# Projecting the destination rows of the first fourteen tiles before the source rows arrive, in the second graph layer

A Trainium2 kernel in raw Bass, reviewed for correctness before it was run.

## The reference

~~~python
import numpy as np
import jax
import jax.numpy as jnp
def _softmax(x, axis=-1):
    return jax.nn.softmax(x, axis=axis)
def _gelu(x):
    return jax.nn.gelu(x, approximate=True)
def _silu(x):
    return jax.nn.silu(x)
def _sigmoid(x):
    return jax.nn.sigmoid(x)
def _layernorm(x, axis=-1, eps=1e-05):
    m = jnp.mean(x, axis=axis, keepdims=True)
    v = jnp.var(x, axis=axis, keepdims=True)
    return (x - m) / jnp.sqrt(v + eps)
def _scatter_add(tgt, idx, src, axis=0):
    return tgt.at[idx].add(src)
def _segment_sum(src, seg, n):
    return jax.ops.segment_sum(src, seg, n)
kernel_name = 'mk_gnn_resnorm_d2_gnn_r8_7746ac'
def setup_inputs(seed: int=0):
    np.random.seed(seed)
    _w = jnp.asarray
    def _rec_inputs():
        import jax
        import jax.numpy as jnp
        _gk = jax.random.key(seed)
        x = -0.0002117 + 1 * jax.random.normal(jax.random.fold_in(_gk, 1), (12500, 256), jnp.float32)
        src = jax.random.randint(jax.random.fold_in(_gk, 2), (200000,), 0, 12500, jnp.int32)
        dst = jax.random.randint(jax.random.fold_in(_gk, 3), (200000,), 0, 12500, jnp.int32)
        _o = jnp.argsort(dst, stable=True)
        src = src[_o]
        dst = dst[_o]
        return (x, src, dst)
    x, src, dst = _rec_inputs()
    def _L0_gnn_setup():
        import jax, jax.numpy as jnp
        import numpy as np
        N, D_DIM, K, R = (12500, 256, 4, 16)
        E_RAND = 200000
        ETA, LAM, C = (0.5, 0.1, 0.5)
        key = jax.random.key(seed)
        k1, k2, k3, k4 = jax.random.split(key, 4)
        Z = jax.random.normal(k1, (N, D_DIM), jnp.float32)
        U = jax.random.normal(k2, (K, D_DIM, R), jnp.float32) / np.float32(np.sqrt(D_DIM))
        Dmat = jax.random.normal(k3, (D_DIM, D_DIM), jnp.float32) / np.float32(np.sqrt(D_DIM))
        head_w = jnp.ones((K,), jnp.float32) / K
        rnd = jax.random.randint(k4, (2, E_RAND), 0, N)
        loops = jnp.stack([jnp.arange(N), jnp.arange(N)])
        edge_index = jnp.concatenate([rnd, loops], axis=1)
        return {'Z': Z, 'U': U, 'Dmat': Dmat, 'head_w': head_w, 'edge_index': edge_index}
    _L0_gnn_all = _L0_gnn_setup()
    _L0_gnn_in = {k: v for k, v in _L0_gnn_all.items() if k in ('U', 'Dmat', 'head_w')}
    del _L0_gnn_all
    def _L1_gnn_setup():
        import jax, jax.numpy as jnp
        import numpy as np
        N, IN_CH, HEADS, OUT_CH, E = (6250, 256, 4, 64, 100000)
        key = jax.random.key(seed)
        k1, k2, k3, k4, k5 = jax.random.split(key, 5)
        x = jax.random.normal(k1, (N, IN_CH), dtype=jnp.float32)
        edge_index = jax.random.randint(k2, (2, E), 0, N, dtype=jnp.int64)
        bw = float(np.sqrt(6.0 / (IN_CH + HEADS * OUT_CH)))
        ba = float(np.sqrt(6.0 / (HEADS + OUT_CH)))
        weight = jax.random.uniform(k3, (IN_CH, HEADS * OUT_CH), jnp.float32, -bw, bw)
        attn_l = jax.random.uniform(k4, (HEADS, OUT_CH), jnp.float32, -ba, ba)
        attn_r = jax.random.uniform(k5, (HEADS, OUT_CH), jnp.float32, -ba, ba)
        return {'x': x, 'edge_index': edge_index, 'weight': weight, 'attn_l': attn_l, 'attn_r': attn_r}
    _L1_gnn_all = _L1_gnn_setup()
    _L1_gnn_in = {k: v for k, v in _L1_gnn_all.items() if k in ('weight', 'attn_l', 'attn_r')}
    del _L1_gnn_all
    return {'x': x, 'src': src, 'dst': dst, 'L0_gnn_U': _L0_gnn_in['U'], 'L0_gnn_Dmat': _L0_gnn_in['Dmat'], 'L0_gnn_head_w': _L0_gnn_in['head_w'], 'L1_gnn_weight': _L1_gnn_in['weight'], 'L1_gnn_attn_l': _L1_gnn_in['attn_l'], 'L1_gnn_attn_r': _L1_gnn_in['attn_r']}
def reference(x, src, dst, L0_gnn_U, L0_gnn_Dmat, L0_gnn_head_w, L1_gnn_weight, L1_gnn_attn_l, L1_gnn_attn_r):
    import jax
    import jax.numpy as jnp
    def _L0_gnn_ref(Z, U, Dmat, head_w, edge_index):
        import jax, jax.numpy as jnp
        import numpy as np
        N, D_DIM, K, R = (12500, 256, 4, 16)
        E_RAND = 200000
        ETA, LAM, C = (0.5, 0.1, 0.5)
        src, dst = (edge_index[0], edge_index[1])
        scale = np.float32(np.sqrt(R))
        ZU = jnp.einsum('nd,kdr->knr', Z, U)
        zs = ZU[:, src, :]
        zd = ZU[:, dst, :]
        logits = (zs * zd).sum(-1) / scale
        seg_max = jax.vmap(lambda l: jax.ops.segment_max(l, dst, num_segments=N))(logits)
        exp_l = jnp.exp(logits - seg_max[:, dst])
        seg_sum = jax.vmap(lambda e: jax.ops.segment_sum(e, dst, num_segments=N))(exp_l)
        alpha = exp_l / (seg_sum[:, dst] + 1e-16)
        weighted = alpha[..., None] * zs
        agg = jax.vmap(lambda w_: jax.ops.segment_sum(w_, dst, num_segments=N))(weighted)
        w = jax.nn.softmax(head_w)
        ssa = jnp.einsum('k,knr,kdr->nd', w, agg, U)
        Z_half = (1.0 - C) * Z + C * ssa
        DZ = Z_half @ Dmat.T
        residual = Z_half - DZ @ Dmat
        grad_step = Z_half + ETA * (residual @ Dmat)
        return jax.nn.relu(grad_step - ETA * LAM)
    def _L1_gnn_ref(x, edge_index, weight, attn_l, attn_r):
        import jax, jax.numpy as jnp
        import numpy as np
        N, IN_CH, HEADS, OUT_CH, E = (6250, 256, 4, 64, 100000)
        heads, out_ch = attn_l.shape
        n = x.shape[0]
        xt = jnp.matmul(x, weight).reshape(-1, heads, out_ch)
        row, col = (edge_index[0], edge_index[1])
        alpha_l = jnp.einsum('ehd,hd->eh', xt[row], attn_l)
        alpha_r = jnp.einsum('ehd,hd->eh', xt[col], attn_r)
        alpha = jax.nn.softmax(jax.nn.leaky_relu(alpha_l + alpha_r, 0.01), axis=1)
        tmp = jnp.einsum('nh,nhd->nd', alpha[:n], xt[col[:n]])
        out = jnp.broadcast_to(tmp[:, None, :], (n, heads, out_ch))
        return out.reshape(n, heads * out_ch)
    edge_index = jnp.stack([src, dst])
    x = _layernorm(x + _L0_gnn_ref(x, L0_gnn_U, L0_gnn_Dmat, L0_gnn_head_w, edge_index), axis=-1)
    x = _layernorm(x + _L1_gnn_ref(x, edge_index, L1_gnn_weight, L1_gnn_attn_l, L1_gnn_attn_r), axis=-1)
    return x
_drawn_inputs = setup_inputs
def setup_inputs(seed=0):
    import zlib
    import numpy as np
    out = dict(_drawn_inputs(seed))
    spreads = {'L0_gnn_head_w': (0.25, 0.6)}
    factors = {'L0_gnn_U': 2.913}
    for name, (base, spread) in spreads.items():
        noise = np.random.default_rng([zlib.crc32(name.encode()), seed]).standard_normal(out[name].shape)
        drawn = base * np.exp(spread * noise) if base else spread * noise
        out[name] = jnp.asarray(drawn.astype(out[name].dtype))
    for name, factor in factors.items():
        out[name] = (out[name] * factor).astype(out[name].dtype)
    return out
~~~

## The kernel before

This version passed the check below.

Parts that the change does not touch are left out, as marked.

~~~python
from contextlib import ExitStack
import numpy as np
import concourse.bass as bass
from concourse import mybir
from concourse.alu_op_type import AluOpType as ALU
F32 = mybir.dt.float32
I32 = mybir.dt.int32
BF16 = mybir.dt.bfloat16
ACT = mybir.ActivationFunctionType
AX_X = mybir.AxisListType.X
P = 128
N = 12500
E = 200000
D = 256
DC = D // P
K, R = 4, 16
KR = K * R
H, O = 4, 64
HO = H * O
NT = -(-N // P)
ET = -(-E // P)
LASTN = N - (NT - 1) * P
B = 32
S = -(-(ET + NT) // P) * P
SG = S // P
NB = S // B
REAL = ET + NT - 1
LAST = REAL - (NB - 1) * B
G = 8
NG = B // G
RING = 4 * G
EG = -(-ET // G)
LAST_EG = ET - (EG - 1) * G
Q = 4
NSPARE = 4
ZP = 3
AW = KR + K
XW = HO + H
WW = XW + H
NEG = -1e30
PAD = P * (NT + 2)
ETA, LAM, EPS = 0.5, 0.1, 1e-5
T7 = 7
NG7 = NT // T7
STORES = LAST // NSPARE
HALVES = ((0, 4), (4, T7))
YT = 2
NY = NT // YT
ADDED_BY_PE = (0, 2, 4, 6)
YB = 4
ROOM = NT * D + 64
GB = 4
WARM = 64
XB = 4
DW = 6
DRING = 7 * DW
L1_GROUPS = tuple((n, n + 7) for n in range(0, NT - 14, 7)) + ((NT - 14, NT - 10), (NT - 10, NT - 6), (NT - 6, NT - 3), (NT - 3, NT))
NL1 = len(L1_GROUPS)
AHEAD = NL1 - 4
CH = 6
SCAN_PARTS = tuple((c, min(c + CH, AW)) for c in range(0, AW, CH))
assert LAST % NSPARE == 0 and NT % YT == 0 and NY == NB - 3 and G == 2 * Q
assert DRING < NT and T7 * 2 + 4 <= DRING
assert NG7 // 2 == 7 and NT % (2 * T7) == 0 and S % (2 * B) == 0 and ET + NT <= S and E % P in (0, 64)
def spread(ap, axis, n):
    shape = list(ap.shape)
    shape[axis] = n
    return ap.broadcast_to(shape)
def top(ap):
    return ap.bitcast(BF16).rearrange("p j (c two) -> p j c two", two=2)[:, :, :, 1]
class Count:
    def __init__(self):
        self.base, self.n, self.i, self.per = 0, 0, None, 0
    def loop(self, i, per):
        self.base, self.n, self.i, self.per = self.base + self.n, 0, i, per
    def end(self, trips):
        assert self.n == self.per, (self.n, self.per)
        self.base, self.n, self.i, self.per = self.base + self.per * trips, 0, None, 0
    def next(self):
        self.n += 1
        return self.base + self.n + (self.i * self.per if self.i is not None else 0)
def program(nc, x, xT, src_rows, dst_rows, u, dmat, head_w, weight, attn_l, attn_r, out):
    ctx = ExitStack()
    with ctx:
        def sb(name, shape, dt=F32):
            return ctx.enter_context(nc.sbuf_tensor(name, shape, dt))
        def sem(name):
            return ctx.enter_context(nc.semaphore(name))
        reset_rows = nc.dram_tensor("reset_rows", (S, P), F32).ap()
        z_table = nc.dram_tensor("z_table", (NT * P, KR), F32).ap()
        xmz_table = nc.dram_tensor("xmz_table", (NT * P, D), F32).ap()
        x1_table = xmz_table
        arena = sb("arena", [P, ROOM])
        at = [0]
        def part(width):
            a = arena[:, at[0]:at[0] + width]
            at[0] += width
# ... lines 98 to 181 left out
        xat = [AW * (B + 1)]
        def xpart(width):
            a = xin_flat[:, xat[0]:xat[0] + width]
            xat[0] += width
# ... lines 186 to 229 left out
        FIRST_ACC = len(drow)
# ... lines 231 to 233 left out
        psum = [ctx.enter_context(nc.psum_tensor(f"bank{i}", [P, 512], F32)) for i in range(8)]
# ... lines 235 to 290 left out
        FULL = E // P
        HALF = E - FULL * P
# ... lines 293 to 305 left out
        def _(sp):
# ... lines 307 to 314 left out
            for g in range(NG7):
# ... lines 316 to 318 left out
                if g + 4 == NG7:
                    sp.dma_start(dm[:, :, :], dmat.rearrange("(c p) d -> p c d", p=P)).then_inc(weights_in, 16)
                    sp.dma_start(wx[:, :, 0:HO], weight.rearrange("(c p) d -> p c d", p=P)).then_inc(weights_in, 16)
                    sp.dma_start(attn[0:1, 0:HO], attn_r.rearrange("(a h) o -> a (h o)", a=1)).then_inc(weights_in, 16)
                    sp.dma_start(attn[0:1, HO:2 * HO], attn_l.rearrange("(a h) o -> a (h o)", a=1)).then_inc(weights_in, 16)
                    sp.dma_start(hw[0:1, 0, :], head_w.rearrange("(a h) -> a h", a=1)).then_inc(weights_in, 16)
                sp.wait_ge(zf_copied, g + 1)
                sp.dma_start(rows_of(z_table, g * T7, T7), zf[:, g * T7:(g + 1) * T7, :]).then_inc(z_out[g // T7], 16)
            def landed(h, g, uses):
                sp.wait_ge(gathered[h][g], 16 * G * uses)
                sp.nop(nofuse=True).then_inc(copied, 1)
            def copy_steps(b, h, g, uses):
                start = type(b) is int and b < 2
# ... lines 332 to 421 left out
            def group_stored(g):
                sp.wait_ge(table_out[g % 2], 16 * (g // 2 + 1))
                sp.nop(nofuse=True).then_inc(rows_stored, 1)
            for g in range(NG7):
                if g + XB < NG7:
                    sp.wait_ge(y_added, (g + 1) * T7)
                    load_xmz(g + XB)
                sp.wait_ge(x1_ready, (g + 1) * T7)
# ... lines 430 to 433 left out
            for g, (n0, n1) in enumerate(L1_GROUPS):
                sp.wait_ge(out_ready, g + 1)
                if n1 == NT:
                    sp.dma_start(out[N - LASTN:N, :], x1[0:LASTN, NT - 1, :]).then_inc(out_sent[0], 16)
                    n1 = NT - 1
                sp.dma_start(rows_of(out, n0, n1 - n0), x1[:, n0:n1, :]).then_inc(out_sent[g % 2], 16)
            sp.wait_ge(out_sent[0], 16 * ((NL1 + 1) // 2 + 1))
            sp.wait_ge(out_sent[1], 16 * (NL1 // 2))
        @block.gpsimd
        def _(pool):
            nc.gpsimd.iota(iota_i[:, :], [[1, P]], base=0, channel_multiplier=0).then_inc(iotas, 1)
            nc.gpsimd.iota(stepno_i[:, :], [[P, SG]], base=0, channel_multiplier=1).then_inc(iotas, 1)
            pool.wait_ge(walk_ready, 1)
            for g in range(SG):
                pool.indirect_dma_start(dst_step[:, g, :], None, dst_rows,
                                        bass.IndirectOffsetOnAxis(ap=istep_i[:, g:g + 1], axis=0)).then_inc(dst_gathered, 16)
            nc.gpsimd.iota(arow, [[0, S // NSPARE], [1, NSPARE]], base=NT + 1, channel_multiplier=0).then_inc(iotas, 1)
            pool.wait_ge(idx_ready, 1)
            for i in range(2):
                pool.wait_ge(z_out[i], 16 * T7)
            for q in range(EG):
                if q >= 2:
                    pool.wait_ge(tiles_in[q % 2], 16 * G * (q // 2))
                if q == 4:
                    pool.wait_ge(moves_ready, 1)
                if q >= 4:
                    pool.wait_ge(copied, pool.value_load(frees[0:1, q - 4:q - 3], min_val=1, max_val=NB * NG))
                    nc.gpsimd.nop(nofuse=True)
                for e in range(q * G, min((q + 1) * G, ET)):
                    pool.indirect_dma_start(ring[:, e % RING, :], None, z_table,
                                            bass.IndirectOffsetOnAxis(ap=sslot[:, e:e + 1], axis=0)).then_inc(tiles_in[q % 2], 16)
            b = NB - 2
            pool.wait_ge(scan_done, b + 1)
            pool.wait_ge(state_stored, B * b)
            for g in range(NG):
                _, tiles = nc.values_load_multi_w_load_instructions(
                    arow[0:1, b * B + g * G:b * B + (g + 1) * G], engines=[mybir.EngineType.Pool], min_val=0, max_val=NT + NSPARE,
                    skip_runtime_bounds_check_because="the vector engine has clamped the node tile")
                for u in range(g * G, (g + 1) * G):
                    if u >= NSPARE:
                        pool.wait_ge(state_stored, B * b + u - NSPARE + 1)
                    nc.gpsimd.tensor_copy(acc[:, bass.ds(tiles[u % G], 1), :].rearrange("p a c -> p (a c)"), state_a[:, :, 1 + u]
                                          ).then_inc(state_stored, 1)
            tiles = last_tiles(mybir.EngineType.Pool, 3)
            pool.wait_ge(scan_done, NB)
            pool.wait_ge(state_stored, B * (NB - 1))
            for n in range(STORES):
                if n >= 1:
                    pool.wait_ge(last_stored[1], n)
                nc.gpsimd.tensor_copy(acc[:, bass.ds(tiles[n], 1), :].rearrange("p a c -> p (a c)"), state[:, :, 4 + n * NSPARE]
                                      ).then_inc(last_stored[1], 1)
            for g in range(NG7):
                pool.wait_ge(rec_ready, 1 if g < 2 else 2)
                a = acc[:, g * T7:(g + 1) * T7, 0:KR].rearrange("p t (k r) -> p t k r", r=R)
                nc.gpsimd.tensor_tensor(a, a, spread(rec[:, g * T7:(g + 1) * T7, :].rearrange("p t (k a) -> p t k a", a=1), 3, R),
                                        ALU.mult).then_inc(agn_ready, 1)
            def fetch_dst(n):
                pool.indirect_dma_start(drow[n % DRING], None, x1_table,
                                        bass.IndirectOffsetOnAxis(ap=dst1[:, n:n + 1], axis=0)).then_inc(drows_in[n % DRING // DW], 16)
            pool.wait_ge(tab_read, 9)
            for n in range(DRING):
                if n % DW == 0:
                    pool.wait_ge(rows_stored, pool.value_load(dneed[0:1, n + DW - 1:n + DW], min_val=1, max_val=NG7))
                    nc.gpsimd.nop(nofuse=True)
                if n >= FIRST_ACC:
                    done = -(-(n - FIRST_ACC + 1) * D // (T7 * AW))
                    pool.wait_ge(aT_ps, 2 * min(done, NG7))
                fetch_dst(n)
            pool.wait_ge(rows_stored, NG7)
            fetched = DRING
            for n in range(NT):
                h, t = n // T7 % 2, n % T7
                if n >= 2 * T7:
                    pool.wait_ge(gT_ps, n - 2 * T7 + 1)
                pool.indirect_dma_start(xin[:, h, t, :], None, x1_table,
                                        bass.IndirectOffsetOnAxis(ap=src1[:, n:n + 1], axis=0)).then_inc(rows_in[h][t], 16)
                share = -(-(n - 2 * T7 + 1) * (NT - DRING) // (NT - 2 * T7))
                while n >= 2 * T7 and fetched < DRING + share:
                    fetch_dst(fetched)
                    fetched += 1
            assert fetched == NT
        @block.vector
        def _(dve):
            vn = Count()
            PERIOD_STEPS = 3 + 9 + 3
            V = nc.vector
            V.memset(ones_b[:, :], 1.0).then_inc(ones_set, 1)
            V.memset(spare_col[:, 0:1], 1.0)
            V.memset(ones[:, :], 1.0).then_inc(v_step, 1)
            vn.next()
            V.memset(rnext[0:1, P - K:P], 0.0)
            V.memset(backx[0:1, P - K:P], NEG)
            V.memset(z3[:, NT, :, :], 0.0)
            V.memset(carry[0:1, P:P + K], NEG).then_inc(v_step, 1)
            vn.next()
            dve.wait_ge(iotas, 2)
            V.tensor_copy(iota_b[:, :], iota_i[:, :])
            V.tensor_copy(iota_row[:, :], iota_i[:, :]).then_inc(v_step, 1)
            dve.wait_ge(v_step, vn.next())
# ... lines 533 to 672 left out
            V.tensor_copy(dst1[:, :], psum[4][:, 0:P])
            V.tensor_copy(dneed[0:1, :], psum[4][0:1, P:2 * P]).then_inc(tab_read, 1)
            dve.wait_ge(tab_read, 8)
            V.tensor_scalar(dneed_f[0:1, :], dneed[0:1, :], 7, None, ALU.arith_shift_right).then_inc(v_step, 1)
            dve.wait_ge(v_step, vn.next())
            V.tensor_scalar(dneed_f[0:1, :], dneed_f[0:1, :], 147.0, None, ALU.mult).then_inc(v_step, 1)
            dve.wait_ge(v_step, vn.next())
            V.tensor_scalar(dneed_f[0:1, :], dneed_f[0:1, :], 10, None, ALU.arith_shift_right).then_inc(v_step, 1)
            dve.wait_ge(v_step, vn.next())
            V.tensor_scalar(dneed[0:1, :], dneed_f[0:1, :], 1.0, float(NG7), ALU.add, ALU.min).then_inc(tab_read, 1)
            dve.wait_ge(weights_in, 16 * 5)
            V.tensor_reduce(hsum[0:1, 0:1], hw[0:1, 0, :], AX_X, ALU.max).then_inc(v_step, 1)
            dve.wait_ge(v_step, vn.next())
            V.tensor_scalar(hw[0:1, 1, :], hw[0:1, 0, :], hsum[0:1, 0:1], None, ALU.subtract).then_inc(prep_read, 1)
# ... lines 687 to 694 left out
            V.tensor_tensor(wur[:, :, :, :].rearrange("p c k r -> p k c r"), ur[:, :, :, :].rearrange("p c k r -> p k c r"),
                            spread(spread(psum[5][:, 0:K].rearrange("p (k a b) -> p k a b", a=1, b=1), 2, DC), 3, R), ALU.mult).then_inc(prep_read, 1)
            dve.wait_ge(prep_ps, 2)
            V.tensor_tensor(mz[:, :, :].rearrange("p c d -> p (c d)"), dm[:, :, :].rearrange("p c d -> p (c d)"), psum[6][:, :], ALU.subtract).then_inc(v_step, 1)
# ... lines 699 to 749 left out
            def begin_scan(b):
# ... lines 751 to 757 left out
                dve.wait_ge(sums_copied, (b + 1) * (B // Q))
            def scan_parts(to, parts):
                for c0, c1 in parts:
                    part_done = V.tensor_tensor_scan(to[:, c0:c1, :].rearrange("p c j -> p (c j)"), same_row[:, 0:(c1 - c0) * (B + 1)],
# ... lines 762 to 773 left out
            def period(b, h, uses, reused=True, more=True):
# ... lines 775 to 788 left out
                dve.wait_ge(lt_ready, b + 1)
                V.tensor_tensor_scan(fwd0, rs[:, 0:P], mid_ps[:, 0:P], NEG, ALU.add, ALU.max).then_inc(ends_ready, 1)
                if more:
                    copy_indices(b + 1, 1 - h)
# ... lines 793 to 807 left out
                dve.wait_ge(v_step, vn.next())
                V.tensor_tensor_scan(fwd, rs[:, 0:P], mid_ps[:, 0:P], ccol[:, :], ALU.add, ALU.max).then_inc(v_step, 1)
                dve.wait_ge(v_step, vn.next())
                V.tensor_tensor_scan(rev0[:, ::-1], rs_rev, fwd[:, ::-1], NEG, ALU.add, ALU.max).then_inc(heads_ready, 1)
                next_onehot(2)
                dve.wait_ge(heads_row, b + 1)
# ... lines 814 to 825 left out
                dve.wait_ge(v_step, vn.next())
                V.tensor_tensor_scan(rev[:, ::-1], rs_rev, fwd[:, ::-1], dcol[:, :], ALU.add, ALU.max).then_inc(v_step, 1)
                dve.wait_ge(v_step, vn.next())
                V.tensor_tensor(xexp, mid_ps[:, 0:P], rev, ALU.subtract).then_inc(x_ready, 1)
# ... lines 830 to 912 left out
            for k in range(NT + 6):
                if k < NT:
                    g, t = k // T7, k % T7
                    if t == 0:
                        dve.wait_ge(x2_in[g], 16 if g < NG7 - 1 else 32)
                        dve.wait_ge(xmz_in[g % XB], 16 * (g // XB + 1))
                    dve.wait_ge(y_ps, k + 1)
                    if t not in ADDED_BY_PE:
                        b = xmz_buf[g % XB][:, t, :]
                        V.tensor_tensor(b, psum[2 + k % YB][:, 0:D], b, ALU.add).then_inc(y_summed, 1)
                if 1 <= k <= NT:
                    n = k - 1
                    if n % T7 not in ADDED_BY_PE:
                        dve.wait_ge(y_summed, summed_by_dve(n))
                        add_rows(n).then_inc(y_added, 1)
                if k < NT and t in ADDED_BY_PE:
                    add_rows(k).then_inc(y_added, 1)
                if 2 <= k <= NT + 1:
                    n = k - 2
                    dve.wait_ge(y_added, n + 1)
                    V.nop(nofuse=True)
                    V.bn_stats(stats[:, n % T7, :], row(n)).then_inc(stats_ready, 1)
                if 3 <= k <= NT + 2:
                    n = k - 3
                    dve.wait_ge(stats_ready, n + 1)
                    V.nop(nofuse=True)
                    last = V.bn_aggr(mv[:, n // T7 % 2, n % T7, :], stats[:, n % T7, :])
                    if n % T7 == T7 - 1:
                        g = n // T7
                        last.then_inc(v_step, 1)
                        dve.wait_ge(v_step, vn.next())
                        if g >= 2:
                            dve.wait_ge(x1_ready, (g - 1) * T7)
                        inverse_variance(g % 2, T7, var_ready)
                if k >= T7 + 4 and (k - 4) % T7 == 0:
                    g = (k - 4) // T7 - 1
                    norm_bias(g % 2, T7, g, rstd_ready, nb_ready)
            def make_logits(g):
                h, (n0, n1) = g % 2, L1_GROUPS[g]
                m = n1 - n0
                z = lg[:, h, 0:m, :]
                dve.wait_ge(xt1_copied, n1)
                V.scalar_tensor_tensor(z, xto[:, h, 0:m, HO:XW], 0.01, xto[:, h, 0:m, HO:XW], ALU.mult, ALU.max).then_inc(v_step, 1)
                dve.wait_ge(v_step, vn.next())
                V.tensor_reduce(lmax[:, 0:m, 0:1], z, AX_X, ALU.max).then_inc(v_step, 1)
                dve.wait_ge(v_step, vn.next())
                V.tensor_tensor(z, z, spread(lmax[:, 0:m, 0:1], 2, H), ALU.subtract).then_inc(lg_ready, 1)
            def bias_of(g):
                norm_bias(g % 2, L1_GROUPS[g][1] - L1_GROUPS[g][0], g, rstd2_ready, nb2_ready)
            def attend_group(g, n0, n1):
                h, m = g % 2, n1 - n0
                z = lg[:, h, 0:m, :]
                rowsg = xto[:, h, 0:m, 0:HO].rearrange("p t (h o) -> p t h o", h=H)
                if g < AHEAD:
                    make_logits(g)
                    if g >= 1:
                        bias_of(g - 1)
                dve.wait_ge(lg_exp, g + 1)
                V.tensor_reduce(lmax[:, 0:m, 0:1], z, AX_X, ALU.add).then_inc(v_step, 1)
                dve.wait_ge(v_step, vn.next())
                V.reciprocal(lmax[:, 0:m, 1:2], lmax[:, 0:m, 0:1]).then_inc(v_step, 1)
                dve.wait_ge(v_step, vn.next())
                V.tensor_tensor(z, z, spread(lmax[:, 0:m, 1:2], 2, H), ALU.mult).then_inc(v_step, 1)
# ... lines 976 to 985 left out
                y = x1[:, n0:n1, :].rearrange("p t (h o) -> p t h o", h=H)
                for t0 in range(0, m, 2):
                    ts = slice(t0, min(t0 + 2, m))
                    last = V.tensor_tensor(y[:, ts], y[:, ts], spread(tmp[:, ts, :].rearrange("p t (a o) -> p t a o", a=1), 2, H), ALU.add)
                last.then_inc(v_step, 1)
                dve.wait_ge(v_step, vn.next())
                if AHEAD <= g + 1 < NL1:
                    make_logits(g + 1)
                V.nop(nofuse=True)
                for t in range(m):
                    last = V.bn_stats(stats[:, t, :], row(n0 + t))
                last.then_inc(v_step, 1)
                dve.wait_ge(v_step, vn.next())
                V.nop(nofuse=True)
                for t in range(m):
                    last = V.bn_aggr(mv[:, h, t, :], stats[:, t, :])
                last.then_inc(v_step, 1)
                dve.wait_ge(v_step, vn.next())
                if g >= 2:
                    dve.wait_ge(out_ready, g - 1)
                inverse_variance(h, m, var2_ready)
            dve.wait_ge(rows_stored, NG7)
            for g, (n0, n1) in enumerate(L1_GROUPS):
                attend_group(g, n0, n1)
            bias_of(NL1 - 1)
        @block.tensor
        def _(pe):
            T = nc.tensor
            def steps_of(b, g):
                _, tiles = nc.values_load_multi_w_load_instructions(
                    trow[0:1, bass.ds(b * B + g * G, G)], engines=[mybir.EngineType.PE], min_val=0, max_val=NT,
                    skip_runtime_bounds_check_because="the vector engine has clamped the node tile")
                return tiles
            def project_group(g):
                pe.wait_ge(x_in[g % 4], 16 * (g // 4 + 1))
                if g >= 4:
                    pe.wait_ge(zf_copied, g - 3)
                T.nop(nofuse=True)
                for _ in range(WARM // 8):
                    T.matmul(psum[g % 4][:, T7 * KR:T7 * KR + KR], ones_b[:, :], ones_b[:, 0:KR], start=True, stop=True)
                for t in range(T7):
                    for c in range(DC):
                        last = T.matmul(psum[g % 4][:, t * KR:(t + 1) * KR], xq[g % 4][:, c, t * P:(t + 1) * P],
# ... lines 1029 to 1066 left out
            T.matmul(psum[7][:, 0:SG], shift[:, :], lastcol[:, 1:SG + 1], start=True, stop=False)
            T.matmul(psum[7][:, 0:SG], corner[:, :], lastcol[:, 0:SG], start=False, stop=True).then_inc(plast_ready, 1)
            project_group(9)
            pe.wait_ge(tab_read, 3)
# ... lines 1071 to 1078 left out
            T.transpose(psum[4][:, 0:P], okrow[:, 0, :], ident[:, :])
            T.matmul(psum[4][0:1, P:2 * P], okrow[:, 0, P - 1:P], ident[:, :], start=True, stop=True).then_inc(tab_ps, 1)
            pe.wait_ge(weights_in, 16 * 5)
            pe.wait_ge(tab_read, 8)
# ... lines 1083 to 1128 left out
            def period(b, h, xe_uses=None, more=True, dense=True):
# ... lines 1130 to 1138 left out
                pe.wait_ge(logits_ready, b + 1)
                T.transpose(mid_ps[:, 0:P], logits[:, h, :], ident[:, :]).then_inc(lt_ready, 1)
                pe.wait_ge(ends_ready, b + 1)
                T.matmul(row_ps[0:1, 0:P], fwd0[:, P - 1:P], ident[:, :], start=True, stop=True)
                T.matmul(row_ps[0:1, P:2 * P], inmin[:, :], ident[:, :], start=True, stop=True)
                T.matmul(row_ps[0:1, 2 * P:3 * P], resets[:, h, 0:1], ident[:, :], start=True, stop=True).then_inc(ends_row, 1)
                next_transposes(0)
                pe.wait_ge(carry_ready, b + 1)
                T.matmul(row_ps[:, 384:385], carry[0:1, 0:P], ones[0:1, 0:1], start=True, stop=True).then_inc(carry_col, 1)
                next_transposes(1)
                pe.wait_ge(heads_ready, b + 1)
                T.matmul(row_ps[0:1, 0:P], rev0[:, 0:1], ident[:, :], start=True, stop=True).then_inc(heads_row, 1)
                next_transposes(2)
                pe.wait_ge(back_ready, b + 1)
# ... lines 1153 to 1157 left out
                pe.wait_ge(e_ready, b + 1)
                T.transpose(mid_ps[:, 0:P], eexp, ident[:, :]).then_inc(et_ready, 1)
                pe.wait_ge(ratio_ready, b + 1)
                T.matmul(row_ps[:, 386:386 + K], ones[0:1, :], ratio[0:1, 1, :], start=True, stop=True).then_inc(scale_ready, 1)
# ... lines 1162 to 1199 left out
            keep_busy(WARM // 4)
            transpose_sums(0)
            keep_busy(WARM // 4)
            for n in range(NT):
                g, t = n // T7, n % T7
                if n >= YB:
                    if (n - YB) % T7 in ADDED_BY_PE:
                        pe.wait_ge(y_added, n - YB + 1)
                    else:
                        pe.wait_ge(y_summed, summed_by_dve(n - YB))
                if t % 4 == 0:
                    pe.wait_ge(aT_ready, 2 * g + t // 4 + 1)
                by_pe = t in ADDED_BY_PE
                last = T.matmul(psum[2 + n % YB][:, 0:D], aT[g % 2][:, t * P:(t + 1) * P], w3[:, :], start=True, stop=not by_pe)
                if by_pe:
                    if t == ADDED_BY_PE[0]:
                        pe.wait_ge(xmz_in[g % XB], 16 * (g // XB + 1))
                    last = T.matmul(psum[2 + n % YB][:, 0:D], ident[:, :], xmz_buf[g % XB][:, t, :], start=False, stop=True)
                last.then_inc(y_ps, 1)
                if t == (1 if g == 0 else 0) and g < NG7 - 1:
                    transpose_sums(g + 1)
            def transpose_rows(n):
                h, t = n // T7 % 2, n % T7
                pe.wait_ge(rows_in[h][t], 16 * (n // (2 * T7) + 1))
                pe.wait_ge(drows_in[n % DRING // DW], 16 * DW * (n // DRING + 1) if n // DRING * DRING + (n % DRING // DW + 1) * DW <= NT
                           else 16 * (DW * (n // DRING) + NT - (n - n % DW)))
                if n >= GB:
                    pe.wait_ge(gT_ready, n - GB + 1)
                for a, rows_of_tile in enumerate((xin[:, h, t, :], drow[n % DRING])):
                    for c in range(DC):
                        last = T.transpose(gT_bank[n % GB][:, (a * DC + c) * P:(a * DC + c + 1) * P], rows_of_tile[:, c * P:(c + 1) * P], ident[:, :])
                last.then_inc(gT_ps, 1)
            def project_rows(n):
                if n >= YB:
                    pe.wait_ge(xt1_copied, n - YB + 1)
                pe.wait_ge(gT_ready, n + 1)
                to = psum[2 + n % YB]
                for c in range(DC):
                    T.matmul(to[:, 0:XW], gT[n % GB][:, (DC + c) * P:(DC + c + 1) * P], wx[:, c, 0:XW], start=(c == 0), stop=False)
                for c in range(DC):
                    last = T.matmul(to[:, HO:XW], gT[n % GB][:, c * P:(c + 1) * P], wx[:, c, XW:WW], start=False, stop=(c == DC - 1))
                last.then_inc(xt1_ps, 1)
            for n in range(NT + GB - 1):
                if n < NT:
                    transpose_rows(n)
                if n >= GB - 1:
                    project_rows(n - GB + 1)
        @block.scalar
        def _(act):
            A = nc.scalar
            def copy_z(g):
                act.wait_ge(zf_ps, g + 1)
                A.activation(zf[:, g * T7:(g + 1) * T7, :].rearrange("p t c -> p (t c)"), psum[g % 4][:, 0:T7 * KR], ACT.Copy).then_inc(zf_copied, 1)
            def z_part(s, half):
                ts = slice(half * NT // 2, (half + 1) * NT // 2)
                if s == 1:
                    act.wait_ge(z_rest, 2 * half + 1)
                else:
                    act.wait_ge(zf_copied, (half + 1) * T7)
                A.activation(z3[:, ts, s, :], zf[:, ts, :], ACT.Copy).then_inc(z_parts, 1)
            for g in range(8):
                copy_z(g)
            z_part(0, 0)
            for g in range(8, 11):
                copy_z(g)
            z_part(1, 0)
            for g in range(11, NG7):
                copy_z(g)
            z_part(0, 1)
            z_part(1, 1)
            act.wait_ge(prep_read, 1)
            A.activation(hw[0:1, 2, :], hw[0:1, 1, :], ACT.Exp).then_inc(prep_exp, 1)
            def store_states(b, g):
# ... lines 1273 to 1275 left out
                if g == 0:
                    act.wait_ge(scan_done, b + 1)
                    if not (type(b) is int and b == 0):
                        act.wait_ge(state_stored, B * b)
                for u in range(g * G, (g + 1) * G):
                    if u >= NSPARE:
                        act.wait_ge(state_stored, B * b + u - NSPARE + 1)
                    A.activation(acc[:, bass.ds(tiles[u % G], 1), :].rearrange("p a c -> p (a c)"), state[:, :, 1 + u], ACT.Copy
                                 ).then_inc(state_stored, 1)
            def copy_onehots(b, h, g):
                if not (type(b) is int and b == 0):
                    act.wait_ge(zd_ready, NG * (b - 1) + g + 1)
                act.wait_ge(oneT_ps, NG * b + g + 1)
                if g == 0:
                    A.activation(first_col[:, h:h + 1], tr_ps[0][:, 0:1], ACT.Copy)
                A.activation(onehotT[:, g * G:(g + 1) * G, :].rearrange("p j e -> p (j e)"), tr_ps[g % 2][:, :], ACT.Copy).then_inc(oneT_ready, 1)
            def copy_keeps(b):
                A.activation(same[:, :, 1:B + 1], spread(keep[:, bass.ds(b * B, B)].rearrange("p (a j) -> p a j", a=1), 1, CH),
                             ACT.Copy).then_inc(keep_ready, 1)
            def copy_sums(b, first):
                if not first:
                    act.wait_ge(scan_done, b)
                for q in range(B // Q):
                    act.wait_ge(sums_ps, (B // Q) * b + q + 1)
                    A.activation(sums[:, :, 1 + q * Q:1 + (q + 1) * Q].rearrange("p c j -> p j c"),
                                 sum_ps[q % 2][:, 0:Q * AW].rearrange("p (j c) -> p j c", c=AW), ACT.Copy).then_inc(sums_copied, 1)
                    if q == B // Q - 2:
                        copy_keeps(b)
            def period(b, h, more=True, dense=True):
# ... lines 1305 to 1314 left out
                if more:
                    copy_onehots(b + 1, 1 - h, 2)
                act.wait_ge(x_ready, b + 1)
                A.activation(eexp, xexp, ACT.Exp, scale=float(R) ** -0.5).then_inc(e_ready, 1)
                A.activation(ratio[0:1, 1, :], ratio[0:1, 0, :], ACT.Exp, scale=float(R) ** -0.5).then_inc(ratio_ready, 1)
                if more:
                    copy_onehots(b + 1, 1 - h, 3)
                if dense:
                    act.wait_ge(xmz_ps, b)
                    if not (type(b) is int and b == 1):
                        act.wait_ge(xmz_out, 16 * (b - 1))
                    A.activation(xmz, zd_ps[1][:, :], ACT.Copy, bias=-ETA * LAM).then_inc(xmz_copied, 1)
                copy_sums(b, first)
                if not first and more:
                    store_states(b - 1, 0)
                    store_states(b - 1, 1)
            act.wait_ge(tab_read, 8)
            for g in range(NG):
                copy_onehots(0, 0, g)
# ... lines 1334 to 1340 left out
            tiles = last_tiles(mybir.EngineType.Activation, 0)
            act.wait_ge(scan_done, NB)
            act.wait_ge(state_stored, B * (NB - 1))
            for n in range(STORES):
                if n >= 1:
                    act.wait_ge(last_stored[0], n)
                A.activation(acc[:, bass.ds(tiles[n], 1), :].rearrange("p a c -> p (a c)"), state[:, :, 1 + n * NSPARE], ACT.Copy
                             ).then_inc(last_stored[0], 1)
            def root(g, h, m, variance, ready):
                act.wait_ge(variance, g + 1)
                A.activation(rstd[:, h, 0:m, 0], rstd[:, h, 0:m, 2], ACT.Sqrt).then_inc(ready, 1)
            def copy_sums_T(g):
                if g >= 2:
                    act.wait_ge(y_ps, (g - 1) * T7)
                for q in range(2):
                    act.wait_ge(aT_ps, 2 * g + q + 1)
                    n = 4 if q == 0 else T7 - 4
                    A.activation(aT[g % 2][:, q * 4 * P:(q * 4 + n) * P], psum[q][0:KR, 0:n * P], ACT.Copy).then_inc(aT_ready, 1)
            def norm_row(n, h, t):
                return A.activation(x1[:, n, :], x1[:, n, :], ACT.Identity, bias=rstd[:, h, t, 1:2], scale=rstd[:, h, t, 0:1])
            copy_sums_T(0)
            copy_sums_T(1)
            for g in range(NG7):
                if g + 2 < NG7:
                    copy_sums_T(g + 2)
                root(g, g % 2, T7, var_ready, rstd_ready)
                act.wait_ge(nb_ready, g + 1)
                for t in range(T7):
                    norm_row(g * T7 + t, g % 2, t).then_inc(x1_ready, 1)
            def copy_rows_T(n):
                act.wait_ge(gT_ps, n + 1)
                if n >= GB:
                    act.wait_ge(xt1_ps, n - GB + 1)
                A.activation(gT[n % GB], gT_bank[n % GB][:, :], ACT.Copy).then_inc(gT_ready, 1)
            def copy_xt(n, g, n0):
                act.wait_ge(xt1_ps, n + 1)
                if n == n0 and g >= 2:
                    act.wait_ge(xt_used, g - 1)
                A.activation(xto[:, g % 2, n - n0, 0:XW], psum[2 + n % YB][:, 0:XW], ACT.Copy).then_inc(xt1_copied, 1)
            def exp_logits(g, n0, n1):
                act.wait_ge(lg_ready, g + 1)
                z = lg[:, g % 2, 0:n1 - n0, :]
                A.activation(z, z, ACT.Exp).then_inc(lg_exp, 1)
            def load_function(f, column):
                A.activation(spare_col[:, column:column + 1], spare_col[:, 0:1], f)
            def finish_group(g, n0, n1):
                act.wait_ge(nb2_ready, g + 1)
                for n in range(n0, n1):
                    last = norm_row(n, g % 2, n - n0)
                last.then_inc(out_ready, 1)
            def copy_group(g):
                n0, n1 = L1_GROUPS[g]
                for n in range(n0, n1):
                    if n + GB - 1 < NT:
                        copy_rows_T(n + GB - 1)
                    copy_xt(n, g, n0)
            def root_of(g):
                root(g, g % 2, L1_GROUPS[g][1] - L1_GROUPS[g][0], var2_ready, rstd2_ready)
            load_function(ACT.Exp, 1)
            for n in range(GB - 1):
# ... lines 1401 to 1422 left out
_INS = ["x", "src", "dst", "L0_gnn_U", "L0_gnn_Dmat", "L0_gnn_head_w", "L1_gnn_weight", "L1_gnn_attn_l", "L1_gnn_attn_r"]
def kernel(**inputs):
# ... lines 1425 to 1435 left out
    for name, a in laid.items():
        arrays[f"in_{name}"] = a
        args.append(nc.dram_tensor(f"in_{name}", a.shape, mybir.dt.from_np(a.dtype), kind="ExternalInput").ap())
    out = nc.dram_tensor("out_0", (N, D), F32, kind="ExternalOutput").ap()
# ... lines 1440 to 1443 left out
~~~

## The change

The second layer's tensor work waits until every row of `x1_table` has been stored, because source rows can come from anywhere, while the sorted destination rows are available much sooner. The change transposes and projects the destination rows of the first `EARLY` = 14 tiles right after the first layer's row loop. The otherwise idle vector engine evacuates those results, and the freed slots of `drow` are refilled early. When the source rows of these tiles arrive, only their four scores per row are computed and added to the logits. All later tiles keep the combined path, with every counter shifted by 14.

~~~diff
--- before.py
+++ after.py
@@ -53,15 +53,17 @@
 WARM = 64
 XB = 4
 DW = 6
 DRING = 7 * DW
+EARLY = 2 * T7
+REFILL = 2 * DW
 L1_GROUPS = tuple((n, n + 7) for n in range(0, NT - 14, 7)) + ((NT - 14, NT - 10), (NT - 10, NT - 6), (NT - 6, NT - 3), (NT - 3, NT))
 NL1 = len(L1_GROUPS)
 AHEAD = NL1 - 4
 CH = 6
 SCAN_PARTS = tuple((c, min(c + CH, AW)) for c in range(0, AW, CH))
 assert LAST % NSPARE == 0 and NT % YT == 0 and NY == NB - 3 and G == 2 * Q
-assert DRING < NT and T7 * 2 + 4 <= DRING
+assert DRING < NT and T7 * 2 + 4 <= DRING and REFILL <= EARLY and L1_GROUPS[1][1] == EARLY
 assert NG7 // 2 == 7 and NT % (2 * T7) == 0 and S % (2 * B) == 0 and ET + NT <= S and E % P in (0, 64)
 def spread(ap, axis, n):
     shape = list(ap.shape)
     shape[axis] = n
@@ -498,18 +500,24 @@
                 if n >= FIRST_ACC:
                     done = -(-(n - FIRST_ACC + 1) * D // (T7 * AW))
                     pool.wait_ge(aT_ps, 2 * min(done, NG7))
                 fetch_dst(n)
+            for n in range(DRING, DRING + REFILL):
+                if n % DW == 0:
+                    pool.wait_ge(rows_stored, pool.value_load(dneed[0:1, n + DW - 1:n + DW], min_val=1, max_val=NG7))
+                    nc.gpsimd.nop(nofuse=True)
+                pool.wait_ge(gT_ps, n - DRING + 1)
+                fetch_dst(n)
             pool.wait_ge(rows_stored, NG7)
-            fetched = DRING
+            fetched = DRING + REFILL
             for n in range(NT):
                 h, t = n // T7 % 2, n % T7
                 if n >= 2 * T7:
-                    pool.wait_ge(gT_ps, n - 2 * T7 + 1)
+                    pool.wait_ge(gT_ps, EARLY + n - 2 * T7 + 1)
                 pool.indirect_dma_start(xin[:, h, t, :], None, x1_table,
                                         bass.IndirectOffsetOnAxis(ap=src1[:, n:n + 1], axis=0)).then_inc(rows_in[h][t], 16)
-                share = -(-(n - 2 * T7 + 1) * (NT - DRING) // (NT - 2 * T7))
-                while n >= 2 * T7 and fetched < DRING + share:
+                share = -(-(n - 2 * T7 + 1) * (NT - DRING - REFILL) // (NT - 2 * T7))
+                while n >= 2 * T7 and fetched < DRING + REFILL + share and fetched - DRING <= max(EARLY - 1, n - 2 * T7):
                     fetch_dst(fetched)
                     fetched += 1
             assert fetched == NT
         @block.vector
@@ -950,9 +958,12 @@
             def make_logits(g):
                 h, (n0, n1) = g % 2, L1_GROUPS[g]
                 m = n1 - n0
                 z = lg[:, h, 0:m, :]
-                dve.wait_ge(xt1_copied, n1)
+                dve.wait_ge(xt1_copied, EARLY + n1)
+                if n1 <= EARLY:
+                    V.tensor_tensor(xto[:, h, 0:m, HO:XW], xto[:, h, 0:m, HO:XW], xto[:, h, 0:m, XW:WW], ALU.add).then_inc(v_step, 1)
+                    dve.wait_ge(v_step, vn.next())
                 V.scalar_tensor_tensor(z, xto[:, h, 0:m, HO:XW], 0.01, xto[:, h, 0:m, HO:XW], ALU.mult, ALU.max).then_inc(v_step, 1)
                 dve.wait_ge(v_step, vn.next())
                 V.tensor_reduce(lmax[:, 0:m, 0:1], z, AX_X, ALU.max).then_inc(v_step, 1)
                 dve.wait_ge(v_step, vn.next())
@@ -1003,8 +1014,18 @@
                 dve.wait_ge(v_step, vn.next())
                 if g >= 2:
                     dve.wait_ge(out_ready, g - 1)
                 inverse_variance(h, m, var2_ready)
+            for i in range(EARLY + GB - 1):
+                if i < EARLY:
+                    dve.wait_ge(gT_ps, i + 1)
+                    if i >= GB:
+                        dve.wait_ge(xt1_ps, i - GB + 1)
+                    V.tensor_copy(gT[i % GB][:, DC * P:2 * DC * P], gT_bank[i % GB][:, DC * P:2 * DC * P]).then_inc(gT_ready, 1)
+                if i >= GB - 1:
+                    n = i - GB + 1
+                    dve.wait_ge(xt1_ps, n + 1)
+                    V.tensor_copy(xto[:, n // T7, n % T7, 0:XW], psum[2 + n % YB][:, 0:XW]).then_inc(xt1_copied, 1)
             dve.wait_ge(rows_stored, NG7)
             for g, (n0, n1) in enumerate(L1_GROUPS):
                 attend_group(g, n0, n1)
             bias_of(NL1 - 1)
@@ -1217,34 +1238,48 @@
                     last = T.matmul(psum[2 + n % YB][:, 0:D], ident[:, :], xmz_buf[g % XB][:, t, :], start=False, stop=True)
                 last.then_inc(y_ps, 1)
                 if t == (1 if g == 0 else 0) and g < NG7 - 1:
                     transpose_sums(g + 1)
-            def transpose_rows(n):
+            def transpose_rows(i, n, src, dst):
                 h, t = n // T7 % 2, n % T7
-                pe.wait_ge(rows_in[h][t], 16 * (n // (2 * T7) + 1))
-                pe.wait_ge(drows_in[n % DRING // DW], 16 * DW * (n // DRING + 1) if n // DRING * DRING + (n % DRING // DW + 1) * DW <= NT
-                           else 16 * (DW * (n // DRING) + NT - (n - n % DW)))
-                if n >= GB:
-                    pe.wait_ge(gT_ready, n - GB + 1)
+                if src:
+                    pe.wait_ge(rows_in[h][t], 16 * (n // (2 * T7) + 1))
+                if dst:
+                    pe.wait_ge(drows_in[n % DRING // DW], 16 * DW * (n // DRING + 1) if n // DRING * DRING + (n % DRING // DW + 1) * DW <= NT
+                               else 16 * (DW * (n // DRING) + NT - (n - n % DW)))
+                if i >= GB:
+                    pe.wait_ge(gT_ready, i - GB + 1)
                 for a, rows_of_tile in enumerate((xin[:, h, t, :], drow[n % DRING])):
+                    if (src, dst)[a]:
+                        for c in range(DC):
+                            last = T.transpose(gT_bank[i % GB][:, (a * DC + c) * P:(a * DC + c + 1) * P], rows_of_tile[:, c * P:(c + 1) * P], ident[:, :])
+                last.then_inc(gT_ps, 1)
+            def project_rows(i, src, dst):
+                if i >= YB:
+                    pe.wait_ge(xt1_copied, i - YB + 1)
+                pe.wait_ge(gT_ready, i + 1)
+                to = psum[2 + i % YB]
+                if dst:
                     for c in range(DC):
-                        last = T.transpose(gT_bank[n % GB][:, (a * DC + c) * P:(a * DC + c + 1) * P], rows_of_tile[:, c * P:(c + 1) * P], ident[:, :])
-                last.then_inc(gT_ps, 1)
-            def project_rows(n):
-                if n >= YB:
-                    pe.wait_ge(xt1_copied, n - YB + 1)
-                pe.wait_ge(gT_ready, n + 1)
-                to = psum[2 + n % YB]
-                for c in range(DC):
-                    T.matmul(to[:, 0:XW], gT[n % GB][:, (DC + c) * P:(DC + c + 1) * P], wx[:, c, 0:XW], start=(c == 0), stop=False)
-                for c in range(DC):
-                    last = T.matmul(to[:, HO:XW], gT[n % GB][:, c * P:(c + 1) * P], wx[:, c, XW:WW], start=False, stop=(c == DC - 1))
+                        last = T.matmul(to[:, 0:XW], gT[i % GB][:, (DC + c) * P:(DC + c + 1) * P], wx[:, c, 0:XW],
+                                        start=(c == 0), stop=(c == DC - 1 and not src))
+                if src:
+                    scores = to[:, HO:XW] if dst else to[:, 0:H]
+                    for c in range(DC):
+                        last = T.matmul(scores, gT[i % GB][:, c * P:(c + 1) * P], wx[:, c, XW:WW], start=(c == 0 and not dst), stop=(c == DC - 1))
                 last.then_inc(xt1_ps, 1)
+            for i in range(EARLY + GB - 1):
+                if i < EARLY:
+                    transpose_rows(i, i, False, True)
+                if i == GB - 1:
+                    pe.wait_ge(y_added, NT)
+                if i >= GB - 1:
+                    project_rows(i - GB + 1, False, True)
             for n in range(NT + GB - 1):
                 if n < NT:
-                    transpose_rows(n)
+                    transpose_rows(EARLY + n, n, True, n >= EARLY)
                 if n >= GB - 1:
-                    project_rows(n - GB + 1)
+                    project_rows(EARLY + n - GB + 1, True, n - GB + 1 >= EARLY)
         @block.scalar
         def _(act):
             A = nc.scalar
             def copy_z(g):
@@ -1367,17 +1402,22 @@
                 act.wait_ge(nb_ready, g + 1)
                 for t in range(T7):
                     norm_row(g * T7 + t, g % 2, t).then_inc(x1_ready, 1)
             def copy_rows_T(n):
-                act.wait_ge(gT_ps, n + 1)
-                if n >= GB:
-                    act.wait_ge(xt1_ps, n - GB + 1)
-                A.activation(gT[n % GB], gT_bank[n % GB][:, :], ACT.Copy).then_inc(gT_ready, 1)
+                i = EARLY + n
+                act.wait_ge(gT_ps, i + 1)
+                act.wait_ge(xt1_ps, i - GB + 1)
+                width = 2 * DC * P if n >= EARLY else DC * P
+                A.activation(gT[i % GB][:, 0:width], gT_bank[i % GB][:, 0:width], ACT.Copy).then_inc(gT_ready, 1)
             def copy_xt(n, g, n0):
-                act.wait_ge(xt1_ps, n + 1)
+                i = EARLY + n
+                act.wait_ge(xt1_ps, i + 1)
                 if n == n0 and g >= 2:
                     act.wait_ge(xt_used, g - 1)
-                A.activation(xto[:, g % 2, n - n0, 0:XW], psum[2 + n % YB][:, 0:XW], ACT.Copy).then_inc(xt1_copied, 1)
+                if n < EARLY:
+                    A.activation(xto[:, g % 2, n - n0, XW:WW], psum[2 + i % YB][:, 0:H], ACT.Copy).then_inc(xt1_copied, 1)
+                else:
+                    A.activation(xto[:, g % 2, n - n0, 0:XW], psum[2 + i % YB][:, 0:XW], ACT.Copy).then_inc(xt1_copied, 1)
             def exp_logits(g, n0, n1):
                 act.wait_ge(lg_ready, g + 1)
                 z = lg[:, g % 2, 0:n1 - n0, :]
                 A.activation(z, z, ACT.Exp).then_inc(lg_exp, 1)
~~~

## The check

The check is the build for the chip, then a run in the instruction-level simulator with its race detector on. The run must end, and the outputs must be finite and agree with the reference within bounds. The ways it can end:

A. it passes
B. a data race: two accesses to the same memory (SBUF, PSUM or DRAM) that nothing orders, a PSUM bank conflict among them
C. a semaphore race: a wait that different increments can meet, or an increment or clear that is not ordered with a wait and can change what the wait sees
D. deadlock or hang: instructions wait on each other for ever, whether the build finds the cycle, the simulator stops, or the run times out
E. NaN or inf turns up in an output or on the way
F. wrong values: finite, but they differ from the reference by more than the check allows
G. a read of memory that was never written or still holds another tile's data, or an access out of bounds
H. the build refuses the kernel: no space, an operand or instruction that the hardware rules do not allow, or a check of the builder such as low-precision accumulation
I. the chip stops the program with an error

## The review, before the run

Numbers: NT = 98, DRING = 42, REFILL = 12, GB = YB = 4. Step i is the early tile for i < 14 and main tile i − 14 afterwards.

**`drow` ring.** Safe. The refill of tile n waits `gT_ps, n - DRING + 1`, which is the early transpose of the tile it overwrites. Later refills need `fetched - DRING <= max(EARLY - 1, n - 2 * T7)`, and Pool at n has waited for `gT_ps` ≥ n + 1. Tile 56, for example, waits until n = 28, where `gT_ps` ≥ 29 covers main tile 14. `fetched` sticks at 56 until n = 28, catches up near n = 38 and reaches 98 at n = 96, so the assert holds. Every group of six lands well before PE needs it. The last threshold on `drows_in[2]` is 16·14, matching tiles 12–17, 54–59 and 96–97.

**`xin` ring.** Safe: `EARLY + n - 2 * T7 + 1` is exactly the earlier tile's main transpose.

**PSUM handover from layer one.** Safe. `pe.wait_ge(y_added, NT)` precedes the first projection into banks 2–5. PE's last `aT_ready` wait is 28, so the transposed sums have been read.

**`gT_ready`, now incremented by DVE (14) and then ACT.** Safe. `project_rows(13)` waits for 14. ACT cannot add the 15th before `gT_ps` ≥ 15, which PE raises only after that wait.

**`gT` buffers.** Safe. Both writers wait on `xt1_ps, i - GB + 1`. Early tiles use columns 256–511 and their later source halves use 0–255.

**`xt1_copied`, also incremented by DVE (14) and then ACT.** This is the place to trust least. The last early projection, i = 13, waits only for `xt1_copied` ≥ 10. The first main projection, i = 14, waits for 11. At that point DVE may still owe its copies of early tiles 11, 12 and 13, which it issues after all its `gT` copies.

Once i = 14 is projected, `xt1_ps` is 15 and ACT's `copy_xt(0)` may run and increment `xt1_copied`. PE's next projection, i = 15, waits for 12 and writes bank 2 + 15 % 4 = 5. That bank holds early tile 11 (2 + 11 % 4 = 5). The value 12 can come from DVE's copy of tile 11, or from 11 DVE increments plus ACT's first. In the second case PE overwrites bank 5 before DVE has read it. Waits 13 and 14 have the same ambiguity.

Nothing else closes this. ACT's `copy_rows_T` and `copy_xt(0)` wait only on PE counters. PE's `gT_ready` ≥ 16 is ACT's work. `rows_stored` depends on DVE only through work before its early loop, and `rows_in` also through the refill's waits on `gT_ps`, at most 12, which do not need DVE's copies of early tiles 11, 12 and 13. No wait for `xt1_copied` ≥ EARLY separates the phases. In practice DVE finishes long before the source rows land, so the values would probably be right; the ordering proof is what is missing.

**Deadlock.** None found. Early transposes need only destination fetches already issued and, from i = 4 on, DVE's `gT` copies of four steps before, DVE's early loop follows PE in step, and SP's stores of `x1_table` do not depend on either.

**Numerics.** Early tiles keep destination features and scores in `0:XW`. Source scores go to `XW:WW` and are added in `make_logits`. `start`/`stop` flags are complete for all three forms. The added `v_step` increment has its `vn.next()`.

**Shapes.** `xto[..., XW:WW]` needs a width of 264. The declaration is not shown, but the old explicit `0:XW` suggests it is wide enough.

**Aliasing.** `gT` and `xto` are written earlier than before, but after PE and DVE have finished the layer-one loop; a clash with a hidden alias is unlikely.

Chances: A 20, B 9, C 60, D 2, E 1, F 2, G 3, H 3, I 0.
Forecast: C.

## The result

The version failed with a semaphore race.

~~~text
SemaphoreRace: PE (I-22387) waits for semaphore $246 xt1_copied >= 12, which can be met by DVE (I-14819) (incremented it to 12) and also by Activation (I-25662) (incremented it to 15): on hardware the wait may pass after either.
~~~

## The repair

A later version passed the same check. Against the failing version:

~~~diff
--- before.py
+++ after.py
@@ -1271,18 +1271,20 @@
                 if i < EARLY:
                     transpose_rows(i, i, False, True)
                 if i == GB - 1:
                     pe.wait_ge(y_added, NT)
                 if i >= GB - 1:
                     project_rows(i - GB + 1, False, True)
             for n in range(NT + GB - 1):
                 if n < NT:
                     transpose_rows(EARLY + n, n, True, n >= EARLY)
+                if n == GB - 1:
+                    pe.wait_ge(xt1_copied, EARLY)
                 if n >= GB - 1:
                     project_rows(EARLY + n - GB + 1, True, n - GB + 1 >= EARLY)
         @block.scalar
         def _(act):
             A = nc.scalar
             def copy_z(g):
                 act.wait_ge(zf_ps, g + 1)
                 A.activation(zf[:, g * T7:(g + 1) * T7, :].rearrange("p t c -> p (t c)"), psum[g % 4][:, 0:T7 * KR], ACT.Copy).then_inc(zf_copied, 1)
             def z_part(s, half):
~~~

## Why

**The fault.** Two engines in turn increment `xt1_copied`, and nothing makes the first finish before the second starts. The vector engine increments it 14 times in its early loop, with `V.tensor_copy(xto[:, n // T7, n % T7, 0:XW], ...).then_inc(xt1_copied, 1)`. The scalar engine then increments it in `copy_xt`.

PE uses the count to free PSUM banks: `if i >= YB: pe.wait_ge(xt1_copied, i - YB + 1)`. With YB = 4 the wait trails the step by four tiles. The last early projection, i = 13, waits for 10. The first main projection, i = 14, waits for 11. So PE enters the second phase while the vector engine may still owe its copies of tiles 11, 12 and 13.

**How the message arises.** Projection i = 14 raises `xt1_ps` to 15. That meets the `act.wait_ge(xt1_ps, i + 1)` of `copy_xt` for tile 0, so the scalar engine's first increment may now come. PE's next projection, i = 15, waits for 12, the wait the tool names.

In the simulated order the vector engine made the 12th increment and the scalar engine made the 15th, as the tool prints. No chain of waits enforces that order. Eleven vector increments plus one from the scalar engine also make 12.

The wait for 11 is not named because the scalar engine's first increment can only follow that projection.

The ambiguity touches data. Projection i = 15 writes bank 2 + 15 % 4 = 5, where early tile 11 lies (2 + 11 % 4 = 5). If the scalar engine's increment stands in for the vector engine's twelfth, PE may overwrite bank 5 before tile 11 has been copied out.

`gT_ready` also passes from the vector engine to the scalar engine, but it is safe. The wait `pe.wait_ge(gT_ready, i + 1)` in the projection of i = 13 demands all 14 vector increments. PE passes it before the transpose of i = 14, which the scalar engine needs for its first increment.

**The repair.** `if n == GB - 1: pe.wait_ge(xt1_copied, EARLY)` sits in the main loop. At n = 3 it comes before the projection of i = 14. At that point the scalar engine cannot have incremented, since `xt1_ps` is still 14, so only the vector engine's 14 increments can meet the wait.

Every scalar increment now follows that wait. The waits for 11 to 14 are already met when PE reaches them, and later values come from the scalar engine alone. This is a cure: every early copy is ordered before the first main write into banks 2 to 5. It cannot deadlock, because the vector engine's early loop waits for no more than 14 on `gT_ps` and on `xt1_ps`, which PE's early loop has already produced.

The repair has no other lines. The `drow` refill, the fetch pacing and the added scores in `make_logits` stayed as they were, and the version passed, so they are not part of this fault.

**Not settled.** The tool reported the ambiguous wait, not a collision or a wrong value. Whether the failing version's outputs would have agreed with the reference is not shown. A separate semaphore for each copying engine would also remove the ambiguity; not run.

## On a chip

It could do harm on a chip if the vector engine ran late: PE would overwrite bank 5 before tile 11 is copied, or meet the vector engine's read in the same bank and quadrant, which the Trainium skill's page "PSUM — Partial Sum Buffer" says raises an error and returns wrong data. The code allows this order. It needs the source rows to be stored, gathered and transposed before the last three early copies have all finished, which looks unlikely; no timing is shown.

## The review in hindsight

The review forecast C and named the very wait: projection i = 15 waiting for 12, met either by the vector engine's copy of tile 11 or by eleven vector increments plus the scalar engine's first. What decided it was comparing the last early wait, 10, and the first main wait, 11, with the 14 increments owed, and then looking for any other edge that would close the gap.

The list of ambiguous waits stops too soon. "Waits 13 and 14 have the same ambiguity" leaves out later waits, the first of them the wait for 15 at i = 18. By count, eleven vector and four scalar increments meet that one too, since the scalar engine's fourth copy needs only `xt1_ps` of 18. This does not change the forecast.

## What to carry to other kernels

When a change hands one counting semaphore from one incrementing engine to another, find the point where a waiter is sure to have seen all of the first engine's increments, before anything that can release the second engine's first one. A wait that trails its step by the number of buffers does not by itself give that point. Here 11 was demanded where 14 were owed, while the neighbouring `gT_ready` demanded the exact count and was safe. Check for a wait on the full count at the handover, placed before whatever releases the second engine; here adding one was the whole repair.
